# A change to a kernel

A Trainium2 kernel in Tile for eight cores. Each change is traced through the code before it is run; then its result is given, and at the end why.

## The inputs

From the reference program:

~~~python
kernel_name = 'mk_prb_d1_jaxref_r8_bf7ebf'
~~~

The reference program's inputs, by name, type and shape, before any split over the cores:

~~~text
L0_attn_x: bfloat16 [2, 1024, 256]
L0_attn_norm_w: bfloat16 [256]
L0_attn_norm_b: bfloat16 [256]
L0_attn_x_proj_w: bfloat16 [256, 256]
L0_attn_dt_proj_w: bfloat16 [256, 128]
L0_attn_dt_proj_b: bfloat16 [256]
L0_attn_A_log: bfloat16 [256, 64]
L0_attn_D_param: bfloat16 [256]
L0_attn_out_proj_w: bfloat16 [256, 256]
L0_ffn_gate_w: bfloat16 [64, 256]
L0_ffn_gate_bias: bfloat16 [64]
L0_ffn_w_up_shared: bfloat16 [256, 512]
L0_ffn_w_down_shared: bfloat16 [512, 256]
L0_ffn_w1_experts: bfloat16 [64, 256, 128]
L0_ffn_w2_experts: bfloat16 [64, 128, 256]
~~~

## The kernel

This version passes the check below.

~~~python
import ml_dtypes
import numpy as np
import concourse.bass as bass
from concourse import mybir
dt = mybir.dt
ALU = mybir.AluOpType
AF = mybir.ActivationFunctionType
BF = dt.bfloat16
F32 = dt.float32
QUARTER = ("core_b", "hbm")
def input_shard_spec():
    return {
        "L0_attn_x": ("core_a", None, None),
        "L0_attn_dt_proj_w": (QUARTER, None),
        "L0_attn_dt_proj_b": (QUARTER,),
        "L0_attn_A_log": (QUARTER, None),
    }
def kernel(tc, ins, outs):
    with tc.manual_schedule():
        _body(tc, ins, outs)
def _body(tc, ins, outs):
    nc = tc.nc
    V, S, G, T, SY = nc.vector, nc.scalar, nc.gpsimd, nc.tensor, nc.sync
    ins = {n: t[tuple(slice(None) for _ in t.shape)] for n, t in ins.items()}
    out = outs[0][:, :, :]
    NJ, GJ = 32, 8
    J = [2 * i for i in range(8)] + [2 * i + 1 for i in range(8)] + [16 + 2 * i for i in range(8)]
    J += [16 + i for i in (1, 5, 9, 13, 3, 11, 7, 15)]
    CH = [(0, 2), (8, 2), (1, 2), (9, 2), (16, 2), (24, 2), (17, 4), (19, 4)]
    NH = 8
    DB = 5
    EPS = 1e-5
    scr_u = nc.dram_tensor("scr_u", [64, 1024], BF)[:, :]
    scr_w = nc.dram_tensor("scr_w", [64, 256], BF)[:, :]
    eye = nc.inline_tensor(np.eye(256).astype(ml_dtypes.bfloat16), name="eye256")[:, :]
    halves = nc.inline_tensor(np.kron(np.eye(2), np.ones((64, 1))).astype(np.float32), name="halves")[:, :]
    with tc.sbuf_pool(name="c", bufs=1) as P, tc.psum_pool(name="ps", bufs=1) as PS:
        def tl(name, shape, d=F32, **kw):
            return P.tile(shape, d, name=name, **kw)
        def bank(shape, d=F32, tag="hp"):
            return PS.tile(shape, d, name=tag, bufs=2 if tag == "hp" else 1)
        def two_banks():
            return PS.tile([128, 1024], F32, name="dtp", bufs=2)
        xs = tl("xs", [128, 10, 256], BF)
        x_in = ins["L0_attn_x"]
        def load_x(t0, t1):
            SY.dma_start(out=xs[:, t0:t1, :], in_=x_in[0, t0 * 128 : t1 * 128, :].rearrange("(t p) d -> p t d", p=128))
        load_x(0, 2)
        load_x(2, 4)
        xpw = tl("xpw", [128, 2, 256], BF)
        S.dma_start(out=xpw[:], in_=ins["L0_attn_x_proj_w"].rearrange("(a p) d -> p a d", p=128))
        S.preload_act_table_set("natural_log_exp_and_others")
        dtw = tl("dtw", [64, 128], BF)
        SY.dma_start(out=dtw[:], in_=ins["L0_attn_dt_proj_w"])
        vec = tl("vec", [128, 3, 2], BF)
        for i, nm in enumerate(("L0_attn_norm_w", "L0_attn_norm_b")):
            S.dma_start(out=vec[:, i, :], in_=ins[nm].rearrange("(p k) -> p k", k=2))
        alog = tl("alog", [64, 64], BF)
        S.dma_start(out=alog[:], in_=ins["L0_attn_A_log"])
        dtbr = tl("dtbr", [1, 64], BF)
        S.dma_start(out=dtbr[:], in_=ins["L0_attn_dt_proj_b"].unsqueeze(0))
        load_x(4, 8)
        pid = SY.partition_id()
        q = pid % 4
        seq = tl("seq", [128, 2, 64], BF)
        SY.dma_start(out=seq[:], in_=eye[:, bass.ds(q * 64, 64)].rearrange("(p k) m -> p k m", k=2))
        mine = tl("mine", [128, 1])
        SY.dma_start(out=mine[:], in_=halves[:, bass.ds(pid // 4, 1)])
        SY.dma_start(out=xs[:, 8:10, :],
                     in_=x_in[0, bass.ds(q * 256, 256), :].rearrange("(t p) d -> p t d", p=128))
        ones = tl("ones", [128, 128], BF)
        G.memset(ones[:], 1.0)
        ident = tl("ident", [128, 128], BF)
        G.affine_select(out=ident[:], in_=ones[:], pattern=[[-1, 128]], compare_op=ALU.is_equal,
                        fill=0.0, base=0, channel_multiplier=1)
        wps = PS.tile([128, 128], F32, name="hp", bufs=2)
        def dummies(n):
            for i in range(n):
                T.matmul(wps[:], lhsT=ones[:], rhs=ones[:], start=True, stop=True)
        dummies(30)
        lneps = tl("lneps", [128, 2])
        G.memset(lneps[:, 0:1], EPS * EPS)
        G.memset(lneps[:, 1:2], EPS)
        ident2 = tl("ident2", [128, 64], BF)
        G.tensor_add(out=ident2[:], in0=ident[:, 0:64], in1=ident[:, 64:128])
        sel = tl("sel", [128, 32, 2, 64], BF)
        for dh in range(2):
            G.tensor_copy(out=sel[:, :, dh, :],
                          in_=ident2[:, dh * 32 : dh * 32 + 32].unsqueeze(2).to_broadcast([128, 32, 64]))
        vecf = tl("vecf", [128, 3, 2])
        G.tensor_copy(out=vecf[:, 0:2], in_=vec[:, 0:2])
        alogd = tl("alogd", [64, 2, 64], BF)
        G.tensor_copy(out=alogd[:], in_=alog[:].unsqueeze(1).to_broadcast([64, 2, 64]))
        st = tl("st", [128, 10, 6])
        mv = tl("mv", [128, 10, 2])
        rr = tl("rr", [128, 8])
        r1 = tl("r1", [128, 2])
        Brep = tl("Brep", [128, 1024], BF)
        dth = tl("dth", [128, 2, 256], BF)
        uT = tl("uT", [128, 2, 256], BF)
        xhat = tl("ub", [128, 8, 256], BF, bufs=3)
        xnT = tl("wbc", [128, 2, 1024], BF, bufs=2)
        dtwT = tl("dtwT", [128, 64], BF)
        GT = tl("GT", [128, 2, 64], BF)
        xpB = tl("xpB", [128, 2, 2, 64], BF)
        xpC = tl("xpC", [128, 2, 2, 64], BF)
        Asc = tl("Asc", [128, 32])
        def bn(*ts):
            for t in ts:
                V.bn_stats(out=st[:, t, :], in_=xs[:, t, :])
        def aggr(*ts):
            for t in ts:
                V.bn_aggr(out=mv[:, t, :], in_=st[:, t, :])
        def rstd(t0, t1):
            rh = rr[:, t0:t1]
            S.activation(rh, mv[:, t0:t1, 1], AF.Ln, scale=1.0 + EPS, bias=lneps[:, 0:1])
            S.activation(rh, rh, AF.Exp, scale=-0.5)
        def normal(t, E=V):
            E.tensor_scalar(out=xhat[:, t, :], in0=xs[:, t, :], scalar1=mv[:, t, 0:1], scalar2=rr[:, t : t + 1],
                            op0=ALU.subtract, op1=ALU.mult)
        def xpose(h, c, k, ps):
            for t in range(2):
                T.transpose(ps[:, t * 128 : (t + 1) * 128], xhat[:, h * 4 + c * 2 + t, k::2], ident[:])
        def xn(on_act, h, c, k, ps):
            o = xnT[:, k, h * 512 + c * 256 : h * 512 + c * 256 + 256]
            if on_act:
                S.activation(o, ps, AF.Identity, scale=vecf[:, 0, k : k + 1], bias=vecf[:, 1, k : k + 1])
            else:
                V.tensor_scalar(out=o, in0=ps, scalar1=vecf[:, 0, k : k + 1], scalar2=vecf[:, 1, k : k + 1],
                                op0=ALU.mult, op1=ALU.add)
        def halves_mm(tag, w, h, row=None):
            ps = bank([128, 256], tag=tag)
            for hb in range(2):
                if row is not None:
                    T.matmul(ps[hb * 64 : hb * 64 + 64, :], lhsT=row, rhs=ones[0:1, :].unsqueeze(1).to_broadcast([1, 2, 128]),
                             start=True, stop=False)
            for hb in range(2):
                c0 = h * 512 + hb * 256
                for k in range(2):
                    T.matmul(ps[hb * 64 : hb * 64 + 64, :], lhsT=w[:, k, :], rhs=xnT[:, k, c0 : c0 + 256],
                             start=k == 0 and row is None, stop=k == 1)
            return ps
        zcs = {}
        def sp_abs(h, zps):
            zc = zcs[h] = tl("zc", [128, 256], F32, bufs=2)
            S.activation(zc[:], zps[:], AF.Abs)
        def sp_act(h):
            zc = zcs[h]
            S.activation(zc[:], zc[:], AF.Exp, scale=-1.0)
            S.activation(zc[:], zc[:], AF.Ln, bias=1.0)
        def sp_max(h, zps):
            V.scalar_tensor_tensor(out=dth[:, h, :], in0=zps[:], scalar=0.0, in1=zcs[h][:], op0=ALU.max, op1=ALU.add)
        def make_u(h, xqp):
            V.tensor_mul(out=uT[:, h, :], in0=xqp[:], in1=dth[:, h, :])
            for hb in range(2):
                c0 = h * 512 + hb * 256
                SY.dma_start(out=scr_u[:, c0 : c0 + 256], in_=uT[hb * 64 : hb * 64 + 64, h, :])
        def b_mm(h):
            bps = bank([128, 512])
            for k in range(2):
                T.matmul(bps[:], lhsT=xpB[:, k].rearrange("p a b -> p (a b)"), rhs=xnT[:, k, h * 512 : h * 512 + 512],
                         start=k == 0, stop=k == 1)
            return bps
        def b_act(h, bps):
            S.activation(Brep[:, h * 512 : h * 512 + 512], bps[:], AF.Copy)
        ubs = {}
        def new_u(c):
            ubs[c] = tl("ub", [128, 4, 1024], BF, bufs=3)
        def load_u(c, sl=slice(0, 1024)):
            n = sl.stop - sl.start
            for dh in range(2):
                SY.dma_start(out=ubs[c][dh * 64 : dh * 64 + 64, :, sl],
                             in_=scr_u[dh * 32 + CH[c][0] : dh * 32 + CH[c][0] + 3 * CH[c][1] + 1 : CH[c][1], sl]
                             .unsqueeze(0).to_broadcast([64, 4, n]))
        def u_of(t):
            return ubs[t // 4][:, (J[t] - CH[t // 4][0]) // CH[t // 4][1]]
        def spread(ps, src, j, h):
            n = 512 if h is None else 256
            for hb in range(2):
                rhs = src[hb * 64 : hb * 64 + 64].rearrange("p h t -> p (h t)") if h is None else src[hb * 64 : hb * 64 + 64, h, :]
                T.matmul(ps[:, hb * 512 : hb * 512 + n],
                         lhsT=sel[hb * 64 : hb * 64 + 64, J[j]].rearrange("p a b -> p (a b)"),
                         rhs=rhs, start=True, stop=True)
        dAs, dbs, pu = {}, {}, {}
        def half_front(j, h, on_pe):
            ps = two_banks()
            spread(ps, dth, j, h)
            if on_pe:
                pu[j, h] = two_banks()
                spread(pu[j, h], uT, j, h)
            dA = dAs[j, h] = tl("dA", [128, 1024], F32, bufs=4)
            S.activation(dA[:, 0:512].rearrange("p (b t) -> p b t", b=2),
                         ps[:].rearrange("p (b t) -> p b t", b=2)[:, :, 0:256], AF.Exp, scale=Asc[:, J[j] : J[j] + 1])
        def half_db(j, h, on_dve=False):
            db = dbs[j, h] = tl("dbx", [128, 1024], BF, bufs=DB)
            sl = slice(h * 512, h * 512 + 512)
            if (j, h) in pu:
                V.tensor_mul(out=db[:, 0:512].rearrange("p (b t) -> p b t", b=2),
                             in0=pu[j, h][:].rearrange("p (b t) -> p b t", b=2)[:, :, 0:256],
                             in1=Brep[:, sl].rearrange("p (b t) -> p b t", b=2))
            else:
                (V if on_dve else G).tensor_mul(out=db[:, 0:512], in0=u_of(j)[:, sl], in1=Brep[:, sl])
        def half_scan(j, h, hg):
            V.tensor_tensor_scan(out=hg[:, j % GJ, h * 512 : h * 512 + 512], data0=dAs[j, h][:, 0:512],
                                 data1=dbs[j, h][:, 0:512], initial=hg[:, j % GJ, 511:512] if h else 0.0,
                                 op0=ALU.mult, op1=ALU.add)
        def front(j):
            ps = two_banks()
            spread(ps, dth, j, None)
            dA = dAs[j] = tl("dA", [128, 1024], F32, bufs=4)
            S.activation(dA[:].rearrange("p (h b t) -> p h b t", h=2, b=2),
                         ps[:].rearrange("p (b h t) -> p h b t", h=2, b=2), AF.Exp, scale=Asc[:, J[j] : J[j] + 1])
            db = dbs[j] = tl("dbx", [128, 1024], BF, bufs=DB)
            G.tensor_mul(out=db[:], in0=u_of(j), in1=Brep[:])
        def scan(j, hg):
            V.tensor_tensor_scan(out=hg[:, j % GJ, :], data0=dAs[j][:], data1=dbs[j][:], initial=0.0,
                                 op0=ALU.mult, op1=ALU.add)
        ps = bank([128, 64], BF, tag="yp")
        T.transpose(ps[:], dtw[:], ident[0:64, 0:64])
        dummies(9)
        bn(0, 1)
        aggr(0, 1)
        rstd(0, 2)
        S.activation(dtwT[:], ps[:], AF.Copy)
        gps = bank([128, 2, 64], tag="acc")
        for k in range(2):
            T.matmul(gps[:, k, :], lhsT=xpw[:, 0, k::2], rhs=dtwT[:], start=True, stop=True)
        pbc = bank([128, 2, 128], BF, tag="yp")
        for k in range(2):
            T.transpose(pbc[:, k, :], xpw[:, 1, k::2], ident[:])
        bn(2, 3)
        aggr(2, 3)
        normal(0)
        normal(1)
        rstd(2, 4)
        normal(2)
        normal(3)
        S.activation(GT[:], gps[:], AF.Copy)
        S.activation(xpB[:], pbc[:, :, 0:64].unsqueeze(2).to_broadcast([128, 2, 2, 64]), AF.Copy)
        xps = [[bank([128, 256], BF) for k in range(2)], [two_banks()[:].bitcast(BF)[:, 0:256] for k in range(2)]]
        for c in range(2):
            for k in range(2):
                xpose(0, c, k, xps[c][k])
        for c in range(2):
            for k in range(2):
                xn(k == 0, 0, c, k, xps[c][k][:, :])
        bn(4, 5, 6, 7)
        aggr(4, 5, 6, 7)
        S.activation(xpC[:], pbc[:, :, 64:128].unsqueeze(2).to_broadcast([128, 2, 2, 64]), AF.Copy)
        zps0 = halves_mm("acc", GT, 0, dtbr[:])
        aps = bank([128, 64])
        T.matmul(aps[:], lhsT=alogd[:].rearrange("p a b -> p (a b)"), rhs=ident[0:64, 0:64], start=True, stop=True)
        sp_abs(0, zps0)
        S.activation(Asc[0:64, :], aps[0:64, 0:32], AF.Exp)
        S.activation(Asc[64:128, :], aps[64:128, 32:64], AF.Exp)
        G.tensor_scalar_mul(out=Asc[:], in0=Asc[:], scalar1=-1.0)
        sp_act(0)
        rstd(4, 8)
        xqp0 = halves_mm("yp", seq, 0)
        bps0 = b_mm(0)
        b_act(0, bps0)
        sp_max(0, zps0)
        w1s, w2s, wbs = {}, {}, {}
        def load_wbc(c):
            w = wbs[c] = tl("wbc", [128, 16, 256], BF, bufs=2)
            SY.dma_start(out=w[:], in_=scr_w[c * 16 : c * 16 + 16, :].unsqueeze(0).to_broadcast([128, 16, 256]))
        def load_w1(c):
            w1 = w1s[c] = tl("w1", [128, 8, 256], BF, bufs=4)
            SY.dma_start(out=w1[:], in_=ins["L0_ffn_w1_experts"][c * 8 : c * 8 + 8].rearrange("e (p k) i -> p e (k i)", k=2))
        def load_w2(c):
            w2 = w2s[c] = tl("w2", [128, 8, 256], BF, bufs=4)
            SY.dma_start(out=w2[:], in_=ins["L0_ffn_w2_experts"][c * 8 : c * 8 + 8].rearrange("e p d -> p e d"))
        def load_experts(c):
            load_w1(c)
            load_w2(c)
        gw = tl("gw", [64, 256], BF)
        SY.dma_start(out=gw[:], in_=ins["L0_ffn_gate_w"])
        gb = tl("gb", [128, 64], BF)
        SY.dma_start(out=gb[:], in_=ins["L0_ffn_gate_bias"].unsqueeze(0).to_broadcast([128, 64]))
        wo = tl("wo", [128, 2, 256], BF)
        SY.dma_start(out=wo[:], in_=ins["L0_attn_out_proj_w"].rearrange("(a p) d -> p a d", p=128))
        SY.dma_start(out=vec[:, 2, :], in_=ins["L0_attn_D_param"].rearrange("(p k) -> p k", k=2))
        load_experts(0)
        make_u(0, xqp0)
        wup = tl("wup", [128, 2, 512], BF)
        wdn = tl("wdn", [128, 4, 256], BF)
        mvo = tl("mvo", [128, 2, 2])
        SY.dma_start(out=mvo[:], in_=mv[:, bass.ds(q * 2, 2), :])
        SY.dma_start(out=wup[:], in_=ins["L0_ffn_w_up_shared"].rearrange("(p k) i -> p k i", k=2))
        SY.dma_start(out=wdn[:], in_=ins["L0_ffn_w_down_shared"].rearrange("(b p) d -> p b d", p=128))
        for c in range(2):
            new_u(c)
        load_u(1, slice(0, 512))
        nmr = tl("nmr", [128, 2])
        identf = tl("identf", [128, 128], F32)
        G.tensor_copy(out=identf[:], in_=ident[:])
        Wc = tl("Wc", [128, 4, 512], BF)
        G.memset(Wc[:].bitcast(F32), 0.0)
        xn1T = tl("xn1T", [128, 2, 256], BF)
        xn1 = tl("xn1", [128, 2, 256], F32)
        xn1Tf = tl("xn1Tf", [128, 2, 256], F32)
        gwT = tl("gwT", [128, 2, 64], F32)
        sc = tl("sc", [128, 2, 64], F32)
        sb = tl("sb", [128, 2, 64], F32)
        m8 = tl("m8", [128, 16, 8], F32)
        rw = tl("rw", [128, 2, 64], BF)
        def router_s():
            S.activation(r1[:], mvo[:, :, 1], AF.Ln, bias=lneps[:, 1:2])
            S.activation(r1[:], r1[:], AF.Exp, scale=-0.5)
            G.tensor_mul(out=nmr[:], in0=mvo[:, :, 0], in1=r1[:])
            G.tensor_scalar_mul(out=nmr[:], in0=nmr[:], scalar1=-1.0)
        def router_a():
            for t in range(2):
                S.activation(xn1[:, t, :], xs[:, 8 + t, :], AF.Identity, scale=r1[:, t : t + 1], bias=nmr[:, t : t + 1])
        def router_b():
            ps = bank([128, 128], BF)
            for k in range(2):
                T.transpose(ps[:, k * 64 : (k + 1) * 64], gw[:, k::2], ident[0:64, 0:64])
            S.activation(gwT[:].rearrange("p a b -> p (a b)"), ps[:], AF.Copy)
            for k in range(2):
                ps = bank([128, 256])
                for t in range(2):
                    T.transpose(ps[:, t * 128 : (t + 1) * 128], xn1[:, t, k::2], identf[:])
                S.activation(xn1Tf[:, k, :], ps[:], AF.Copy)
            G.tensor_copy(out=xn1T[:], in_=xn1Tf[:])
            lps = bank([128, 2, 64])
            for t in range(2):
                for k in range(2):
                    T.matmul(lps[:, t, :], lhsT=xn1Tf[:, k, t * 128 : (t + 1) * 128], rhs=gwT[:, k, :],
                             start=k == 0, stop=k == 1)
            S.activation(sc[:], lps[:], AF.Exp, scale=-1.0)
            S.activation(sc[:], sc[:], AF.Ln, bias=1.0)
            S.activation(sc[:], sc[:], AF.Exp, scale=-1.0)
        def router_c():
            V.tensor_add(out=sb[:], in0=sc[:], in1=gb[:].unsqueeze(1).to_broadcast([128, 2, 64]))
            yield
            for t in range(2):
                for g in range(8):
                    V.max(out=m8[:, t * 8 + g, :], in_=sb[:, t, g * 8 : g * 8 + 8])
                yield
            gs = tl("gs", [128, 2, 8], F32)
            V.tensor_add(out=gs[:].rearrange("p a b -> p (a b)"), in0=m8[:, :, 0], in1=m8[:, :, 1])
            yield
            g8 = tl("g8", [128, 2, 8], F32)
            t8 = tl("t8", [128, 2, 8], F32)
            mk = tl("mk", [128, 2, 8], F32)
            ms = tl("ms", [128, 2, 64], F32)
            for t in range(2):
                V.max(out=g8[:, t, :], in_=gs[:, t, :])
            yield
            for t in range(2):
                V.tensor_scalar(out=mk[:, t, :], in0=gs[:, t, :], scalar1=g8[:, t, 3:4], scalar2=-1e30,
                                op0=ALU.is_lt, op1=ALU.mult)
            yield
            for t in range(2):
                V.tensor_add(out=ms[:, t, :].rearrange("p (a b) -> p a b", b=8),
                             in0=sb[:, t, :].rearrange("p (a b) -> p a b", b=8),
                             in1=mk[:, t, :].unsqueeze(2).to_broadcast([128, 8, 8]))
            yield
            for t in range(2):
                V.max(out=t8[:, t, :], in_=ms[:, t, :])
            yield
            sm = tl("ssum", [128, 2], F32)
            for t in range(2):
                V.scalar_tensor_tensor(out=ms[:, t, :], in0=ms[:, t, :], scalar=t8[:, t, 5:6], in1=sc[:, t, :],
                                       op0=ALU.is_ge, op1=ALU.mult, accum_out=sm[:, t : t + 1])
            yield
            V.tensor_scalar_add(out=sm[:], in0=sm[:], scalar1=1e-20)
            yield
            V.reciprocal(out=sm[:], in_=sm[:])
            yield
            for t in range(2):
                V.tensor_scalar(out=rw[:, t, :], in0=ms[:, t, :], scalar1=sm[:, t : t + 1], scalar2=2.5,
                                op0=ALU.mult, op1=ALU.mult)
            yield
        def router_d():
            wps = bank([64, 256], BF)
            for t in range(2):
                T.transpose(wps[:, t * 128 : (t + 1) * 128], rw[:, t, :], ident[:])
            wT = tl("wT", [64, 256], BF)
            S.activation(wT[:], wps[:], AF.Copy)
            SY.dma_start(out=scr_w, in_=wT[:])
            load_w1(3)
            load_wbc(0)
            load_w2(3)
        def c_weights():
            cps = bank([128, 64])
            for k in range(2):
                T.matmul(cps[:], lhsT=xpC[:, k].rearrange("p a b -> p (a b)"), rhs=xnT[:, k, 0:64],
                         start=k == 0, stop=k == 1)
            for dh in range(2):
                p = slice(dh * 64, dh * 64 + 64)
                S.activation(Wc[p, :, dh * 16 : dh * 16 + 496 : 33], cps[p, :].rearrange("p (a s) -> p a s", a=4), AF.Copy)
        hg = tl("hg", [128, GJ, 1024], BF, bufs=2)
        def hscan(j, h):
            half_scan(j, h, hg)
        def xn_act(c):
            ps = bank([128, 2, 256], BF)
            for k in range(2):
                xpose(1, c, k, ps[:, k, :])
            for k in range(2):
                xn(True, 1, c, k, ps[:, k, :])
        half_front(0, 0, True)
        normal(4)
        normal(5)
        normal(6, G)
        normal(7, G)
        half_db(0, 0)
        hscan(0, 0)
        xn_act(0)
        half_front(1, 0, True)
        half_db(1, 0)
        xn_act(1)
        hscan(1, 0)
        router_s()
        zps1 = halves_mm("acc", GT, 1, dtbr[:])
        sp_abs(1, zps1)
        sp_act(1)
        half_front(2, 0, True)
        half_db(2, 0)
        xqp1 = halves_mm("yp", seq, 1)
        bps1 = b_mm(1)
        sp_max(1, zps1)
        make_u(1, xqp1)
        b_act(1, bps1)
        hscan(2, 0)
        load_w1(1)
        for c in range(2):
            load_u(c, slice(512, 1024))
        load_w2(1)
        new_u(2)
        load_u(2)
        load_experts(2)
        half_front(3, 0, True)
        half_db(3, 0)
        half_front(4, 0, False)
        half_db(4, 0)
        hscan(3, 0)
        router_a()
        half_front(5, 0, False)
        half_db(5, 0)
        hscan(4, 0)
        half_front(6, 0, False)
        half_db(6, 0)
        hscan(5, 0)
        half_front(7, 0, False)
        half_db(7, 0)
        half_front(0, 1, False)
        half_db(0, 1)
        router_b()
        hscan(6, 0)
        half_front(1, 1, False)
        half_db(1, 1)
        rc = router_c()
        hscan(7, 0)
        c_weights()
        zb = tl("wo", [128, 512], BF)
        ys = [tl(f"ys{g}", [128, 16, 128], BF) for g in range(2)]
        own = tl("xn1", [128, 4, 64, 2], BF)
        zall = tl("zall", [128, 8, 512], BF)
        WoTp = tl("xn1Tf", [128, 2, 2, 256], BF)
        WoTD = tl("xpw", [128, 2, 256], BF)
        state = {"first": True}
        def accumulate(lhsT, rhs, last):
            for t in range(2):
                T.matmul(acc[:, t, :], lhsT=lhsT(t), rhs=rhs, start=state["first"] and t == 0, stop=last,
                         skip_group_check=True)
            state["first"] = False
        rs, ss, avs = {}, {}, {}
        later = []
        pairs = [64, 66] + list(range(0, 64, 2))
        NP, NQ = len(pairs), len(pairs) // 2
        def pair_up(p):
            e0 = pairs[p]
            hp = bank([128, 2, 256])
            for i in range(2):
                for k in range(2):
                    if e0 < 64:
                        lw = w1s[e0 // 8][:, e0 % 8 + i, k * 128 : (k + 1) * 128]
                    else:
                        lw = wup[:, k, (e0 - 64 + i) * 128 : (e0 - 63 + i) * 128]
                    T.matmul(hp[:, i, :], lhsT=lw, rhs=xn1T[:, k, :], start=k == 0, stop=k == 1)
            if p % 2 == 0:
                rs[p // 2] = tl("r", [128, 4, 256], BF, bufs=2)
            S.activation(rs[p // 2][:, p % 2 * 2 : p % 2 * 2 + 2, :], hp[:], AF.Relu)
        def quad_sq(f):
            s = ss[f] = tl("s", [128, 4, 256], BF, bufs=4)
            S.activation(s[:], rs[f][:], AF.Square)
        def quad_mul(f, on_pool):
            avs[f] = ss[f]
            e0 = pairs[2 * f]
            if e0 < 64:
                a = avs[f] = tl("a", [128, 4, 256], BF, bufs=3)
                (G if on_pool else V).tensor_mul(out=a[:], in0=ss[f][:], in1=wbs[e0 // 16][:, e0 % 16 : e0 % 16 + 4, :])
                if e0 % 16 == 12 and e0 // 16 + 2 < 4:
                    later.append((load_wbc, e0 // 16 + 2))
        def pair_down(p):
            a, e0 = avs[p // 2], pairs[p]
            for i in range(2):
                rhs = w2s[e0 // 8][:, e0 % 8 + i, :] if e0 < 64 else wdn[:, e0 - 64 + i, :]
                accumulate(lambda t: a[:, p % 2 * 2 + i, t * 128 : (t + 1) * 128], rhs, False)
            if e0 < 64 and e0 % 8 == 6 and e0 // 8 + 4 < 8:
                later.append((load_experts, e0 // 8 + 4))
        def y_part(yp, hg, s0, s1):
            o = yp[:].rearrange("p (j k) -> p j k", k=16)
            for i in range(s0, s1):
                for a in range(4):
                    T.matmul(o[a * 32 : a * 32 + 32], lhsT=Wc[:, a, i * 32 : i * 32 + 32], rhs=hg[:, :, a * 16 + i :: 64],
                             start=i == 0, stop=i == 15, skip_group_check=True)
        def out_weights():
            G.tensor_copy(out=vecf[:, 2], in_=vec[:, 2])
            for k in range(2):
                ps = bank([128, 2, 128], BF)
                for a in range(2):
                    T.transpose(ps[:, a, :], wo[:, a, k::2], ident[:])
                S.activation(WoTD[:, k, :], ps[:].rearrange("p a b -> p (a b)"), AF.Copy, scale=vecf[:, 2, k : k + 1])
            wop = tl("r", [128, 2, 2, 128], BF, bufs=2)
            for a in range(2):
                for dh in range(2):
                    G.tensor_copy(out=wop[:, a, dh, :].rearrange("p (g q j) -> p g q j", g=2, q=4),
                                  in_=wo[:, a, :].rearrange("p (q h g j) -> p h g q j", q=4, h=2, g=2)[:, dh])
            for g in range(2):
                for dh in range(2):
                    ps = bank([128, 2, 128], BF)
                    for a in range(2):
                        for b in range(2):
                            T.transpose(ps[b * 64 : b * 64 + 64, a, :], wop[:, a, dh, g * 64 : g * 64 + 64], ident[:])
                    S.activation(WoTp[:, g, dh, :], ps[:].rearrange("p a b -> p (a b)"), AF.Copy,
                                 scale=1.0 if g else mine[:, 0:1])
        sends = [(0, 8), (8, 16), (16, 24), (24, 31), (31, 32)]
        NS = len(sends)
        with tc.collective(replica_groups=[list(range(8))], shared_outs=[ys[0][:], ys[1][:], zall[:]], sems=NS + 1) as cc:
            incs = {}
            dests = [[(0, 0, 2, 8)], [(0, 1, 2, 8)], [(1, 0, 2, 8)], [(1, 1, 4, 4), (1, 3, 8, 2), (1, 7, 16, 1)],
                     [(1, 15, 16, 1)]]
            def send(i, tb):
                incs[i] = 0
                r0 = 0
                for g, p0, step, n in dests[i]:
                    incs[i] += cc.remote_dma_broadcast_einops(
                        ys[g][p0::step].rearrange("p k f -> p (k f)"), tb[r0 : r0 + n * 16, :],
                        remote_sem=cc.sems[i], repeat="R (j k) f -> S (R j) (k f)", sizes={"k": 16})
                    r0 += n * 16
            n_up = n_sq = n_mul = n_down = 0
            acc = None
            LA = 3
            def advance(want, last=False):
                nonlocal n_up, n_sq, n_mul, n_down
                while n_up < min(want, NP) or last and n_down < NP:
                    if n_up < NP:
                        pair_up(n_up)
                        n_up += 1
                    if n_sq < NQ and (n_up > 2 * n_sq + 2 or n_up == NP):
                        quad_sq(n_sq)
                        n_sq += 1
                    if n_mul < n_sq - (0 if n_sq == NQ else mul_lag):
                        quad_mul(n_mul, n_mul in (1, 4, 7, 10, 14))
                        n_mul += 1
                    for _ in range(2 if n_mul == NQ else 1):
                        if n_down < 2 * (n_mul - (0 if n_mul == NQ else 1)):
                            pair_down(n_down)
                            n_down += 1
            mul_lag = 2
            for j in range(NH):
                if j + 2 < NH:
                    half_front(j + 2, 1, False)
                    half_db(j + 2, 1, j + 2 == NH - 1)
                else:
                    front(j + 2)
                if j == 2:
                    new_u(3)
                    load_u(3)
                    acc = PS.tile([128, 2, 256], F32, name="acc", bufs=1)
                    for k in range(2):
                        accumulate(lambda t: xn1T[:, k, t * 128 : (t + 1) * 128], WoTD[:, k, :], False)
                    T.matmul(acc[:], lhsT=ident[:], rhs=xs[:, 8:10, :], start=False, stop=False, skip_group_check=True)
                if j == 4:
                    assert next(rc, None) is None
                    router_d()
                if j in (1, 3, 5, 6, 7):
                    advance(n_up + 1)
                hscan(j, 1)
                if j == 0:
                    out_weights()
                for _ in range(4 if j == 0 else 3):
                    next(rc, None)
            new_u(4)
            load_u(4)
            load_wbc(1)
            front(NH + 2)
            n_front = NH + 3
            yq = []
            waiting, turning = [], []
            yq.append([hg, 0, 0, None])
            def y_work(n):
                if not yq:
                    return
                it = yq[0]
                hg_, i, r0, yp = it
                m = (sends[i][1] - sends[i][0]) * 16
                if r0 == 0:
                    yp = it[3] = PS.tile([128, m], F32, name="yp", bufs=1) if i < NS - 1 else bank([128, m])
                it[2] = r1 = min(16, r0 + n)
                y_part(yp, hg_, r0, r1)
                if r1 == 16:
                    yb = tl("yb", [128, m], BF, bufs=2)
                    if i == NS - 1:
                        V.tensor_copy(out=yb[:], in_=yp[:])
                    else:
                        S.activation(yb[:], yp[:], AF.Copy)
                    turning.append((i, m, yb))
                    yq.pop(0)
            def turn(i, m, yb):
                tb = tl("tb", [m, 128], BF, bufs=2)
                tp = bank([m, 128], BF)
                T.transpose(tp[:], yb[:], ident[:])
                o = tb[:].rearrange("p (a s d) -> p a d s", d=2, a=4)
                ti = tp[:].rearrange("p (a d s) -> p a d s", d=2, a=4)
                if i < NS - 1:
                    S.activation(o, ti, AF.Copy)
                else:
                    V.tensor_copy(out=o, in_=ti)
                waiting.append((i, tb))
            def warm(n):
                wps = two_banks()
                for i in range(n):
                    T.matmul(wps[:, 0:512], lhsT=ident[:], rhs=hg[:, 0, 0:512], start=i == 0, stop=i == n - 1)
            for j in range(NH, NJ - 1):
                if j % GJ == 0:
                    hg = tl("hg", [128, GJ, 1024], BF, bufs=2)
                ahead = min(NJ - 1, j + (3 if j < NH + 15 else 2))
                while n_front <= ahead:
                    front(n_front)
                    n_front += 1
                if j % 4 == 2 and j // 4 + 3 < 8:
                    new_u(j // 4 + 3)
                    load_u(j // 4 + 3)
                scan(j, hg)
                for f, c in [later.pop(0) for _ in range(len(later))]:
                    f(c)
                while waiting:
                    send(*waiting.pop(0))
                advance(5 + -(-(j - NH + 1) * (NP - 5) // 20), j == NH + 20)
                if j == NH + 14:
                    for i in range(2):
                        cc.wait_inc(cc.sems[i], incs[i], acquire=[ys[0][:]])
                    SY.dma_start(out=own[:].rearrange("p k t d -> p (k t d)"),
                                 in_=ys[0][:].rearrange("p k f -> p (k f)")[:, bass.ds(q * 512, 512)])
                if j == NH + 18:
                    for dh in range(2):
                        accumulate(lambda t: own[:, 2 * t : 2 * t + 2].rearrange("p k t d -> p (k t) d")[:, :, dh], WoTp[:, 0, dh, :], False)
                if j == NH + 21:
                    S.activation(zb[:], acc[:].rearrange("p a b -> p (a b)"), AF.Copy)
                    incz = cc.remote_dma_broadcast_einops(zall[:], zb[:], remote_sem=cc.sems[NS], repeat="R p c -> S p R c")
                while turning:
                    turn(*turning.pop(0))
                if j == NJ - 2:
                    warm(5)
                y_work(8)
                if j % GJ == GJ - 1:
                    yq.append([hg, j // GJ, 0, None])
            yq.append([hg[:, 0 : GJ - 1, :], 3, 0, None])
            scan(NJ - 1, hg)
            y_work(16)
            warm(2)
            turn(*turning.pop(0))
            send(*waiting.pop(0))
            yq.append([hg[:, GJ - 1 : GJ, :], 4, 0, None])
            y_work(16)
            warm(1)
            turn(*turning.pop(0))
            send(*waiting.pop(0))
            cc.wait_inc(cc.sems[NS], incz, acquire=[zall[:]])
            last = [two_banks() for b in range(2)]
            ops = [[PS.tile([128, 512], F32, name=n, bufs=2 if n == "hp" else 1)[:] for n in ns] for ns in (("acc", "hp"), ("yp", "hp"))]
            ops += [[last[b][:, c * 512 : c * 512 + 512] for b in range(2)] for c in range(2)]
            for c in (2, 3, 0, 1):
                T.matmul(ops[c][0], lhsT=ident[:], rhs=zall[:, c, :], start=True, stop=False, skip_group_check=True)
            for i in range(2, NS):
                cc.wait_inc(cc.sems[i], incs[i], acquire=[ys[1][:]])
        def tail_mm(c, i):
            for dh in range(2):
                for b in range(2):
                    p, t0 = slice(b * 64, b * 64 + 64), (c * 2 + i) * 128
                    T.matmul(ops[c][b][:, i * 256 : i * 256 + 256],
                             lhsT=ys[1][p].rearrange("p k (t d) -> p (k t) d", d=2)[:, t0 : t0 + 128, dh],
                             rhs=WoTp[p, 1, dh, :], start=b == 1 and dh == 0, stop=dh == 1, skip_group_check=True)
        obs = {}
        def tail_out(c, i0, i1):
            if c not in obs:
                obs[c] = tl("s", [128, 2, 2, 256], BF, bufs=4)
            sl = slice(i0 * 256, i1 * 256)
            for b in range(2):
                o = obs[c][:, b].rearrange("p i d -> p (i d)")[:, sl]
                if b == 0:
                    S.activation(o, ops[c][b][:, sl], AF.Copy)
                else:
                    V.tensor_add(out=o, in0=ops[c][b][:, sl], in1=zall[:, 4 + c, sl])
                if c:
                    (SY if b else S if c == 3 else G).dma_start(
                        out=out[b, c * 256 : c * 256 + 256, :].rearrange("(i p) d -> p i d", p=128), in_=obs[c][:, b])
            if c == 0:
                SY.dma_start(out=out[:, i0 * 128 : i1 * 128, :].rearrange("b p d -> p b d"), in_=obs[c][:, :, i0])
        for c, i in ((0, 0), (0, 1), (1, 0), (1, 1)):
            tail_mm(c, i)
        tail_out(0, 0, 1)
        tail_out(0, 1, 2)
        for c, i in ((2, 0), (2, 1), (3, 0), (3, 1)):
            tail_mm(c, i)
        for c in range(1, 4):
            tail_out(c, 0, 2)
~~~

## The check

Each version is built for the chip and then run in the instruction-level simulator with its race detector on. The run must end, and the outputs must be finite and agree with the reference within bounds. A version can fail by a data race, a semaphore race, a deadlock, NaN or inf, wrong values, a read of memory that it has not written, or a refusal by the build. The simulator fills memory that was never written with NaN and refuses most reads of bytes that still belong to an earlier tile. Tile gives a tile its slot at its first write; tiles of one tag take their slots in the order in which the code first writes them, while other ready work may be reordered; a deadlock over slots is found when the kernel is built. The race detector takes semaphore waits and drains, with what follows from them, as order. Queue order serves between TensorE's matmuls and transposes, except in the row-tile case below; on another engine it does not order a compute instruction's write after an earlier compute instruction's read, whatever the distance. It also counts as data races, when nothing orders them, two engines on one PSUM bank and 32-partition quadrant, reads included; two matmuls from different row tiles of one tiling mode into one bank and quadrant; and two Pool instructions in which different Q7 cores both read or both write the same 16 partitions, the cores being counted from each operand's start partition. A wait on an engine's compute instruction covers its earlier compute instructions. Most reads of SBUF or PSUM bytes last written under another tensor's name are refused, padding included.

## Change 1, to the kernel above

~~~diff
--- before.py
+++ after.py
@@ -29,6 +29,7 @@
     CH = [(0, 2), (8, 2), (1, 2), (9, 2), (16, 2), (24, 2), (17, 4), (19, 4)]
     NH = 8
     DB = 5
+    RB = 3
     EPS = 1e-5
     scr_u = nc.dram_tensor("scr_u", [64, 1024], BF)[:, :]
     scr_w = nc.dram_tensor("scr_w", [64, 256], BF)[:, :]
@@ -481,17 +482,25 @@
                         lw = wup[:, k, (e0 - 64 + i) * 128 : (e0 - 63 + i) * 128]
                     T.matmul(hp[:, i, :], lhsT=lw, rhs=xn1T[:, k, :], start=k == 0, stop=k == 1)
             if p % 2 == 0:
-                rs[p // 2] = tl("r", [128, 4, 256], BF, bufs=2)
+                rs[p // 2] = tl("r", [128, 4, 256], BF, bufs=RB)
             S.activation(rs[p // 2][:, p % 2 * 2 : p % 2 * 2 + 2, :], hp[:], AF.Relu)
+        def on_pool(f):
+            return f in (1, 4, 7, 10, 14)
         def quad_sq(f):
-            s = ss[f] = tl("s", [128, 4, 256], BF, bufs=4)
+            if on_pool(f):
+                return
+            s = ss[f] = tl("s", [128, 4, 256], BF, bufs=3)
             S.activation(s[:], rs[f][:], AF.Square)
-        def quad_mul(f, on_pool):
-            avs[f] = ss[f]
+        def quad_mul(f):
+            avs[f] = ss.get(f)
             e0 = pairs[2 * f]
             if e0 < 64:
                 a = avs[f] = tl("a", [128, 4, 256], BF, bufs=3)
-                (G if on_pool else V).tensor_mul(out=a[:], in0=ss[f][:], in1=wbs[e0 // 16][:, e0 % 16 : e0 % 16 + 4, :])
+                w = wbs[e0 // 16][:, e0 % 16 : e0 % 16 + 4, :]
+                if on_pool(f):
+                    G.scalar_tensor_tensor(out=a[:], in0=rs[f][:], scalar=2.0, in1=w, op0=ALU.pow, op1=ALU.mult)
+                else:
+                    V.tensor_mul(out=a[:], in0=ss[f][:], in1=w)
                 if e0 % 16 == 12 and e0 // 16 + 2 < 4:
                     later.append((load_wbc, e0 // 16 + 2))
         def pair_down(p):
@@ -514,7 +523,7 @@
                 for a in range(2):
                     T.transpose(ps[:, a, :], wo[:, a, k::2], ident[:])
                 S.activation(WoTD[:, k, :], ps[:].rearrange("p a b -> p (a b)"), AF.Copy, scale=vecf[:, 2, k : k + 1])
-            wop = tl("r", [128, 2, 2, 128], BF, bufs=2)
+            wop = tl("r", [128, 2, 2, 128], BF, bufs=RB)
             for a in range(2):
                 for dh in range(2):
                     G.tensor_copy(out=wop[:, a, dh, :].rearrange("p (g q j) -> p g q j", g=2, q=4),
@@ -554,7 +563,7 @@
                         quad_sq(n_sq)
                         n_sq += 1
                     if n_mul < n_sq - (0 if n_sq == NQ else mul_lag):
-                        quad_mul(n_mul, n_mul in (1, 4, 7, 10, 14))
+                        quad_mul(n_mul)
                         n_mul += 1
                     for _ in range(2 if n_mul == NQ else 1):
                         if n_down < 2 * (n_mul - (0 if n_mul == NQ else 1)):
@@ -688,7 +697,7 @@
         obs = {}
         def tail_out(c, i0, i1):
             if c not in obs:
-                obs[c] = tl("s", [128, 2, 2, 256], BF, bufs=4)
+                obs[c] = tl("s", [128, 2, 2, 256], BF, bufs=3)
             sl = slice(i0 * 256, i1 * 256)
             for b in range(2):
                 o = obs[c][:, b].rearrange("p i d -> p (i d)")[:, sl]
~~~

### Trace

1. The hunks in order.
 - `RB = 3` is a new constant.
 - `pair_up` takes tag "r" with `bufs=RB`, three slots instead of two.
 - `on_pool(f)` becomes a function over (1, 4, 7, 10, 14).
 - `quad_sq` returns at once for those quads, and tag "s" drops from four slots to three.
 - `quad_mul` loses its second argument. Pool quads issue `G.scalar_tensor_tensor` over `rs[f]` with `pow` 2.0, then a multiply by the weights.
 - `wop` uses `bufs=RB`.
 - The call becomes `quad_mul(n_mul)`.
 - `tail_out` takes "s" with three slots.
 - No PSUM tile and no semaphore of the collective changes.

2. Space. An "r" tile is 4 × 256 × 2 = 2048 bytes per partition, and an "s" tile is the same. One slot is added and one removed, so the total stays as it was.

3. Names. `on_pool` was only a parameter of `quad_mul`, and `half_front` uses `on_pe`, so nothing is shadowed. `avs[f] = ss.get(f)` gives None for a Pool quad. Does `pair_down` ever read that None? `pairs = [64, 66] + list(range(0, 64, 2))` makes f = 0 the only quad with e0 of 64 or more, and 0 is not a Pool quad. Every other f overwrites `avs[f]` with `a`. `later.append((load_wbc, ...))` still runs for f = 4 (e0 = 12) and f = 8 (e0 = 28).

4. Emission order in `advance`, with NP = 34, NQ = 17 and `mul_lag = 2`.
 - `quad_sq(k)` is emitted when `n_up > 2 * n_sq + 2`, that is at n_up = 2k + 3, after `pair_up(2k + 2)`.
 - `quad_mul(k)` needs n_sq = k + 3, which comes at n_up = 2k + 7.
 - `pair_down(k)` runs one per trip from n_up = 9, so it comes at n_up = 9 + k in the middle of the run.
 - Skipping the square does not stop `n_sq += 1`, so the counters are unchanged.

5. Is `rs[1]` complete when Pool reads it? Its halves are written by `pair_up(2)` and `pair_up(3)`, while `quad_mul(1)` comes at n_up = 9. Both Relu writes cover [128, 4, 256] in full. The other operand, `wbs[0]`, comes from `load_wbc(0)` in `router_d` at j = 4; `quad_mul(1)` is reached at j = 10, where `advance` asks for 5 + ceil(87 / 20) = 10. So each byte has a writer under its own name, and Tile carries the edges.

6. Can tag "r" deadlock? The tiles come in the order `wop`, r0, r1, r2, r3, r4. At `pair_up(8)`, which writes r4, r1 is still held by `quad_mul(1)` at n_up = 9, and r3 by `quad_sq(3)`, also at n_up = 9. r2 was released by `quad_sq(2)` at n_up = 7, so a third slot is free.
 If slots instead rotated strictly, the Relu into r4 would wait for Pool's `quad_mul(1)`, which stands later in the code. Would that close a cycle? It needs r1, `wbs[0]` and the first "a" slot, and the Pool work ahead of it is the `front` multiplies, emitted before `pair_up(8)`. None of these wait on that Relu, so even then the wait ends.

7. A later trip, the same question for r7 at `pair_up(14)`. r4 is held until `quad_mul(4)` at n_up = 15, and r6 until `quad_sq(6)` at n_up = 15. r5 went with `quad_sq(5)` at n_up = 13, leaving a slot. Under rotation `quad_mul(4)` would need the "a" slot of a1, freed by `pair_down(3)` at n_up = 12, before `pair_up(14)`. For r10, `quad_mul(7)` needs a4, freed by `pair_down(9)` at n_up = 18, before `pair_up(20)`. For r13, `quad_mul(10)` needs a7, freed by `pair_down(15)` at n_up = 24, before `pair_up(26)`. After quad 14 only r15 and r16 follow. No cycle appears.

8. Tag "s" with three slots. The tiles in order are s0, s2, s3, s5, s6, s8, s9, s11, s12, s13, s15, s16.
 - s5 at n_up = 13 needs s0, freed by `pair_down(1)` at 10.
 - s6 at 15 needs s2, freed by `quad_mul(2)` at 11.
 - s9 at 21 needs s5, freed at 17.
 - s16 at n_up = 34 needs s12, freed by `quad_mul(12)` at 31.
 - In the tail, `obs[3]` takes the slot of `obs[0]`, whose output DMAs on `SY` are issued earlier and wait on nothing of `obs[3]`.
 The smaller pool suffices.

9. Races. A Relu into a reused "r" slot follows the Pool read through Tile's release. All Pool operands start at partition 0, so core k keeps its own 16 partitions in each instruction. Nothing here touches PSUM, which GpSimd cannot reach.

10. Values. `scalar=2.0, op0=ALU.pow, op1=ALU.mult` gives r² · w, in the operand order of the passing `sp_max` (in0 op0 scalar, then op1 in1). r is never negative after Relu, and 0 to the power 2 is 0. Leaving out the bf16 rounding of the square changes little.

11. Legality of the instruction. Its operands are bf16 in SBUF with matching [128, 4, 256] shapes, so memory and shape raise nothing. Does the Pool engine have the instruction at all? In this kernel `scalar_tensor_tensor` occurs only on `V` (`sp_max` and `router_c`). Pool is given `tensor_mul`, `tensor_add`, `tensor_copy`, `tensor_scalar`, `tensor_scalar_mul`, `affine_select` and `memset`.
 `router_s` writes `G.tensor_mul(out=nmr...)` and then `G.tensor_scalar_mul(... scalar1=-1.0)`, a pair that one Pool `scalar_tensor_tensor` would cover. That is a hint, not proof.
 The Trainium skill's GPSIMD engine reference describes Pool instructions as entries in a resident dispatch table of software kernels, so an opcode needs its own kernel there. The operations it works through are `tensor_tensor`, `iota` and cross-partition work. The skill does not say that the scalar-tensor-tensor form exists on Pool, nor that `pow` is accepted there. No printed line closes this suspicion.

12. Weighing. Slots, values, ordering and space all close on printed lines. The riskiest access, the late Pool read of `rs[f]`, is covered by the third "r" slot and Tile's release. What stays open is `G.scalar_tensor_tensor` with `ALU.pow`: if Pool lacks that form, the build would refuse it on every schedule, before any run. If it is legal, the version should pass. The forecast leans narrowly to a refusal at build.

Verdict before the run: the build refuses it (chance of passing: 45 in 100).

### Result

The version was refused by the build.

~~~text
ValueError: I-836: Engine Pool is invalid for TensorScalarPtr instruction. Must be DVE. A scalar_tensor_tensor runs only on the Vector engine (DVE), and the compiler refuses the program. Use nc.vector.scalar_tensor_tensor
~~~

## Trying a fix

Step 11 found it: the message rejects "Engine Pool" for the "TensorScalarPtr instruction", which is the new `G.scalar_tensor_tensor` in `quad_mul`. A repair needs Pool-legal instructions for r² · w without ScalarE's square; two `G.tensor_mul` keep those five quads on Pool.

~~~diff
--- before.py
+++ after.py
@@ -499,5 +499,6 @@
                 w = wbs[e0 // 16][:, e0 % 16 : e0 % 16 + 4, :]
                 if on_pool(f):
-                    G.scalar_tensor_tensor(out=a[:], in0=rs[f][:], scalar=2.0, in1=w, op0=ALU.pow, op1=ALU.mult)
+                    G.tensor_mul(out=a[:], in0=rs[f][:], in1=w)
+                    G.tensor_mul(out=a[:], in0=a[:], in1=rs[f][:])
                 else:
                     V.tensor_mul(out=a[:], in0=ss[f][:], in1=w)
~~~

The passing kernel already issues `G.tensor_mul` on bf16 SBUF operands, so the refusal should go. The product is rounded to bf16 between the multiplies, as the square was before. Both instructions start at partition 0, and Tile orders the second after the first. Space is unchanged. Three "r" slots suffice if any free slot may be taken: at r4 only r1 and r3 are held. A strict rotation is the remaining risk, now first tested by a full build. Chance of passing: 87 in 100.

The patched version passed the check.

The run confirms that the build accepts the pair of `G.tensor_mul` and that the check passes with three slots each for tags "r" and "s"; the patched version was not run on a chip. The patch cures the fault: Pool still works from `rs[f]` and ScalarE issues no Square for those five quads. It gives up the fused instruction, so Pool issues two multiplies per quad. No printed line needs the same mending.

## Why change 1 failed

The rule is stated by the message itself: a `scalar_tensor_tensor` is an instruction of the Vector engine alone. The refusal depends on engine and instruction kind; no slot, byte or order enters into it. Before the change, `sp_max` and `router_c` called it on `V`, and the Pool quads in `quad_mul` used `tensor_mul`, so these lines were safe.

On a chip. The build refuses this version, so no program exists and nothing reaches a chip.

The trace in hindsight. The forecast was right. Step 11 decided it: it noted that `scalar_tensor_tensor` stood only on `V`, and that `router_s` issues two Pool instructions that one of that kind would cover, and left the suspicion open. It rested on inference, which the message now replaces with a rule.

Whether Pool accepts `ALU.pow` stays open, since the patched version no longer uses it. The slot, space and value conclusions of steps 2 and 6 to 10 could not be tested on the refused version. The patched version keeps the slot counts and passed, which agrees with them, though it holds `rs[f]` until a second Pool multiply and rounds the product in a different place. The run does not show how strict rotation of the slots would behave.

To carry over. When a change fuses work into one instruction on `G`, check that this instruction kind is allowed on Pool before tracing slots and order; here `scalar_tensor_tensor` is Vector-only although `tensor_mul` runs on both.
